# A change to a kernel

A Trainium2 kernel in raw Bass. Each change is traced through the code before it is run; then its result is given, and at the end why.

## The inputs

The reference program's inputs, by name, type and shape:

~~~text
x: float32 [64, 128, 512]
ctx_2048: float32 [64, 128, 512]
L0_attn_Wq: float32 [512, 512]
L0_attn_bq: float32 [512]
L0_attn_Wk: float32 [512, 512]
L0_attn_bk: float32 [512]
L0_attn_Wv: float32 [512, 512]
L0_attn_bv: float32 [512]
L0_attn_Wo: float32 [512, 512]
L0_attn_bo: float32 [512]
L0_xattn_Wi: float32 [1536, 16]
L0_xattn_bi: float32 [16]
L0_xattn_Wf: float32 [1536, 16]
L0_xattn_bf: float32 [16]
L0_xattn_ln_scale: float32 [512]
L0_ffn_select_weight: float32 [8, 512, 8]
L0_ffn_select_mean_diff: float32 [8, 512]
L0_ffn_imp_center: float32 [8]
L0_ffn_imp_slope: float32 [8]
L0_ffn_lora_update: float32 [8, 512, 8]
L0_ffn_lora_degen: float32 [8, 512, 8]
L0_ffn_bias_w: float32 [8, 512]
L0_ffn_debias_w: float32 [8, 512]
~~~

## The kernel

This version passes the check below. Parts that the changes do not touch are left out, as marked.

~~~python
from collections import namedtuple
from contextlib import ExitStack
import concourse.bass as bass
from concourse import mybir
ALU = mybir.AluOpType
ACT = mybir.ActivationFunctionType
AX_X = mybir.AxisListType.X
F32 = mybir.dt.float32
F32R = mybir.dt.float32r
BF16 = mybir.dt.bfloat16
P = 128
NT = 64
E = 512
CH = E // P
H = 16
D = E // H
HD = D + 1
G = 16
GW = 32 + H
TW = P + 4
NX = 8
NR = 8
NW = 2 * NX * NR + NX
NL = NX * NR + NX
LN_EPS = 1e-5
ML_EPS = 1e-6
LAGS = 6
PADS = 5
PEEL = 10
WARM = 62
class Tile:
    def __init__(self, k, regs=None, dma=None, u=None):
        self.k, self.regs, self.dma, self.u = k, regs, dma, u
    def older(self, n):
        return Tile(self.k - n, self.regs, self.dma, self.u)
    def parity(self):
        return self.k % 2
    def real(self):
        return self.regs is not None or 0 <= self.k < NT
    def index(self):
        return self.k if self.u is None else self.u * 2 + self.k
def upto(tile, back=0):
    if tile.regs is None:
        return min(max(tile.k + 1 - back, 0), NT)
    return tile.regs[tile.k + 1 - back]
def upto_quarter(tile, j):
    if tile.regs is None:
        return 4 * tile.k + j + 1
    return tile.regs[("quarter", 4 * tile.k + j + 1)]
def landed(tile, pieces):
    if tile.dma is None:
        return 16 * pieces * (tile.k // 2 + 1)
    return tile.dma[(pieces, tile.k // 2 + 1)]
def stored(tile):
    return 16 * tile.k if tile.dma is None else tile.dma[("out", tile.k)]
def bass_decoder(nc, x, ctx, wq, wk, wv, wo, bqkv, bo, rope, ident, mask_l, mask_r, head_rows,
                 w_gate, b_gate, ln_scale, w_expert, debias, degen, expert_rows, out):
    with ExitStack() as stack:
        def sb(name, shape, dt=F32):
            return stack.enter_context(nc.sbuf_tensor(name, shape, dt))
        def sem(name):
            return stack.enter_context(nc.semaphore(name))
# ... lines 63 to 71 left out
        pair_l = sb("pair_l", [P, P], BF16)
        pair_r = sb("pair_r", [P, P], BF16)
        wg_sb = sb("wg_sb", [P, 3, CH, GW])
        wg_ctx = sb("wg_ctx", [P, CH, GW])
        bg_sb = sb("bg_sb", [GW, 1])
        lns_sb = sb("lns_sb", [P, E])
        wx_sb = sb("wx_sb", [P, CH, NW])
        debias_sb = sb("debias_sb", [P, CH, NX])
        wx_prod = sb("wx_prod", [P, CH, NW])
        wx_shift = sb("wx_shift", [P, NW])
        degen_sb = sb("degen_sb", [NL, E])
        xrow_sb = sb("xrow_sb", [P, 3, NX])
        half_neg = sb("half_neg", [P, H])
        xb = [sb(f"xb{i}", [P, E]) for i in range(2)]
        xr = [sb(f"xr{i}", [P, E]) for i in range(2)]
        x_high = sb("x_high", [P, CH, P], F32R)
        x_low = sb("x_low", [P, CH, P], F32R)
        QT = sb("QT", [P, E])
        KT = sb("KT", [P, E])
        v_sb = sb("v_sb", [P, E])
        VG = sb("VG", [P, 4, CH, D])
        neg_max = sb("neg_max", [P, 4, 4])
        ex = sb("ex", [P, 4, 4, 32])
        PT = sb("PT", [P, 4, 4, 32])
        w_sum = sb("w_sum", [P, 4, 4])
        w_rec = sb("w_rec", [P, 4, 4])
        O_high = sb("O_high", [P, E], F32R)
        O_low = sb("O_low", [P, E], F32R)
        r1 = sb("r1", [P, E])
        st1 = sb("st1", [P, 6])
        mv1 = sb("mv1", [P, 2])
        ve1 = sb("ve1", [P, 1])
        rs1 = sb("rs1", [P, 1])
        x1 = [sb(f"x1_{i}", [P, E]) for i in range(2)]
        cb = [sb(f"cb{i}", [P, E]) for i in range(2)]
        c1 = [sb(f"c1_{i}", [P, H, D]) for i in range(2)]
        x1T = [sb(f"x1T{i}", [P, CH, P]) for i in range(2)]
        cT = [sb(f"cT{i}", [P, CH, P]) for i in range(2)]
        gs = sb("gs", [GW, P])
        g_abs = sb("g_abs", [GW, P])
        g_neg = sb("g_neg", [H, P])
        g_exp = sb("g_exp", [GW, P])
        g_ln = sb("g_ln", [H, P])
        Fs = sb("Fs", [H, P])
        M_row = sb("M_row", [H, P])
# ... lines 117 to 119 left out
        Dx = [sb(f"Dx{i}", [P, 4, CH, P]) for i in range(2)]
        v_dram = nc.dram_tensor("v_rows", (2, P, E), F32, kind="Internal").ap()
        m_dram = nc.dram_tensor("m_rows", (2, H, P), F32, kind="Internal").ap()
        HT = sb("HT", [P, CH, P])
        Hs = sb("Hs", [P, CH, TW])
        h_abs = sb("h_abs", [P, H])
        h_n1 = sb("h_n1", [P, H])
        h_n2 = sb("h_n2", [P, H])
        h_nn = sb("h_nn", [P, H])
        sq = sb("sq", [P, H, D])
        h_var = sb("h_var", [P, H])
        h_ve = sb("h_ve", [P, H])
        h_rs = sb("h_rs", [P, H])
        r2 = sb("r2", [P, E])
        st2 = sb("st2", [P, 6])
        mv2 = sb("mv2", [P, 2])
        ve2 = sb("ve2", [P, 1])
        rs2 = sb("rs2", [P, 1])
        x2 = [sb(f"x2_{i}", [P, E]) for i in range(2)]
        rs2sq = sb("rs2sq", [P, 1])
        x2sq = [sb(f"x2sq{i}", [P, 1]) for i in range(2)]
        x2T = sb("x2T", [P, CH, P])
        fz = sb("fz", [P, 2 * NX * NR])
        fz2 = sb("fz2", [P, NX, NR])
        f_sc = sb("f_sc", [P, NX])
        f_n1 = sb("f_n1", [P, NX])
        f_n2 = sb("f_n2", [P, NX])
        f_n3 = sb("f_n3", [P, NX])
        f_s = sb("f_s", [P, NX])
        f_u = sb("f_u", [P, NX])
        f_v = sb("f_v", [P, NX])
        f_e = sb("f_e", [P, NX])
        f_e1 = sb("f_e1", [P, NX])
        gate = sb("gate", [P, NX])
        g_max = sb("g_max", [P, 1])
        g_key = sb("g_key", [P, NX])
        g_kmax = sb("g_kmax", [P, 1])
        g_rest = [sb(f"g_rest{i}", [P, 1]) for i in range(2)]
        L = sb("L", [P, NL])
        LT = sb("LT", [NL, P])
        y3 = [sb(f"y3_{i}", [P, E]) for i in range(2)]
        st3 = sb("st3", [P, 6])
        mv3 = sb("mv3", [P, 2])
        ve3 = sb("ve3", [P, 1])
        rs3 = sb("rs3", [P, 1])
        nm3 = sb("nm3", [P, 1])
        yo = sb("yo", [P, E])
        quad = stack.enter_context(nc.psum_tensor("quad", [P, 4, 512], F32))
        bank = {i: stack.enter_context(nc.psum_tensor(f"bank{i}", [P, 512], F32)) for i in range(4, 8)}
        once = """const_in w_in bias_step prod_set shift_ps scale_set
            shift_set pads_set high_set low_set center_set mean_set""".split()
        each = """xT_ps xhigh_sb xlow_sb q_ps k_ps v_ps QT_sb KT_sb v_sb xres_sb
            S_ps max_sb sub_sb ex_sb sum_sb rec_sb exn_sb PT_sb
            O_ps Ohigh_sb Olow_sb proj_ps r1_sb st1_sb mv1_sb ve1_sb rs1_sb x1_sb
            x1T_ps x1T_sb cT_ps cT_sb c1_sb gate_ps gs_sb gsum_sb gabs_sb gexp_sb gln_sb
            Fs_sb a_sb M_sb FM_sb aT_ps acol_sb QK_ps HT_ps HT_sb H_ps Hs_sb sq_sb
            habs_sb hn1_sb hn2_sb hnn_sb hvar_sb hve_sb hrs_sb y1_sb y2_sb r2_sb
            st2_sb mv2_sb ve2_sb rs2_sb x2_sb rs2sq_sb
            x2T_ps x2T_sb F_ps fz_sb fz2_sb fn1_sb fn2_sb fn3_sb fs_sb fu_sb fv_sb fe_sb fe1_sb
            gate_sb gmax_sb gkey_sb gkmax_sb oh_sb L_sb LT_ps LT_sb Y_ps y3_sb st3_sb mv3_sb
            ve3_sb rs3_sb nm3_sb yo_sb""".split()
        four = "Dx_sb Dm_sb C_sb".split()
        two = "x_in c_in r_in mb_in v_in".split()
        semaphores = {n: sem(n) for n in once + each + ["y_out", "m_out", "v_out"]}
        semaphores |= {n: [sem(f"{n}{j}") for j in range(4)] for n in four}
        semaphores |= {n: [sem(f"{n}{j}") for j in range(2)] for n in two}
        s = namedtuple("Semaphores", semaphores)(**semaphores)
        w_in = [[Dx[0][:, i].rearrange("p c n -> p (c n)") for i in range(CH)],
                [Dx[1][:, i].rearrange("p c n -> p (c n)") for i in range(CH)],
                [Mb[0][:, 4 * c:4 * c + 4, :].rearrange("p g n -> p (g n)") for c in range(CH)],
                [Mb[1][:, 4 * c:4 * c + 4, :].rearrange("p g n -> p (g n)") for c in range(CH)]]
        bias_in = [t[0:1, :] for t in (y3[0], y3[1], yo)]
        bias_rest = [t[0:1, :] for t in (x1[0], x1[1], x2[0])]
# ... lines 193 to 199 left out
        CONST_IN = 16 * len(consts)
        def flat(t):
            return t[:].rearrange("p w v n -> p (w v n)")
        def chunks(t):
            return t[:].rearrange("p c n -> p (c n)")
        def edge(eng, t, *pairs):
            if t.regs is None:
                for semaphore, back in pairs:
                    eng.wait_ge(semaphore, upto(t, back))
        def steps(eng, step, stop=NT):
            for k in range(PEEL):
                step(Tile(k))
            with eng.Fori(PEEL // 2, stop // 2) as u:
                regs = {k: eng.snap(u * 2 + k) for k in range(-LAGS - 2, 3)}
                dma = {(n, k): eng.snap(u * (16 * n) + 16 * n * k) for n in (1, 4) for k in range(-1, 2)}
                dma |= {("out", k): eng.snap(u * 32 + 16 * k) for k in range(-LAGS, 3)}
                for k in range(2):
                    step(Tile(k, regs, dma, u))
            for k in range(stop, NT + LAGS):
                step(Tile(k))
# ... lines 220 to 222 left out
        def _(sp):
            sp.wait_ge(s.center_set, 1)
            for dst, src in consts:
                sp.dma_start(dst, src).then_inc(s.const_in, 16)
            def load_x(t):
                for w in range(4):
                    rows = xb[t.parity()][32 * w:32 * w + 32, :]
                    sp.dma_start(rows, x_v[t.index(), w]).then_inc(
                        s.x_in[t.parity()], 16)
            def load_res(t):
                sp.dma_start(xr[t.parity()][:], x[t.index()]).then_inc(s.r_in[t.parity()], 16)
            def load_ctx(t):
                sp.dma_start(cb[t.parity()][:], ctx[t.index()]).then_inc(s.c_in[t.parity()], 16)
            def store(t):
                sp.wait_ge(s.yo_sb, upto(t))
                sp.dma_start(out[t.index()], yo[:]).then_inc(s.y_out, 16)
            def spread_M(t):
                sp.wait_ge(s.M_sb, upto(t))
                edge(sp, t, (s.Dx_sb[3], 2))
                sp.dma_start(m_dram[t.parity()], M_row[:]).then_inc(s.m_out, 16)
                sp.wait_ge(s.m_out, stored(t.older(-1)))
                sp.dma_start(Mb[t.parity()][:], m_dram[t.parity()].unsqueeze(0).broadcast_to([P, H, P])).then_inc(
                    s.mb_in[t.parity()], 16)
            def store_v(t):
                sp.wait_ge(s.v_sb, upto(t))
                sp.dma_start(v_dram[t.parity()], v_sb[:]).then_inc(s.v_out, 16)
            def load_VG(t):
                sp.wait_ge(s.v_out, stored(t.older(-1)))
                sp.wait_ge(s.O_ps, upto(t, 1))
                source = v_dram[t.parity()].rearrange("(u m) (h d) -> (m h) u d", m=8, d=D)
                sp.dma_start(VG[:].rearrange("p w c d -> p (w c) d"), source).then_inc(s.v_in[t.parity()], 16)
            load_x(Tile(0))
            load_res(Tile(0))
            load_ctx(Tile(0))
            for n, w in enumerate((wq, wk, wv, wo)):
                for c in range(CH):
                    sp.dma_start(w_in[n][c], w[c * P:(c + 1) * P]).then_inc(s.w_in, 16)
            load_x(Tile(1))
            def step(a):
                n2, n1, c, f = a.older(-2), a.older(-1), a.older(1), a.older(6)
                if n2.real():
                    sp.wait_ge(s.xT_ps, upto(n2, 2))
                    load_x(n2)
                if a.real():
                    store_v(a)
                if n1.real():
                    sp.wait_ge(s.r1_sb, upto(n1, 2))
                    load_res(n1)
                if f.real():
                    store(f)
                if a.real():
                    load_VG(a)
                if c.real():
                    spread_M(c)
                if n1.real():
                    sp.wait_ge(s.c1_sb, upto(n1, 2))
                    load_ctx(n1)
            steps(sp, step, NT - 2)
            sp.wait_ge(s.y_out, 16 * NT)
        @block.tensor
        def _(pe):
            mm = nc.tensor.matmul
            def transposes(dst, src):
                for c in range(CH):
                    last = nc.tensor.transpose(dst[:, c * P:(c + 1) * P], src[:, c * P:(c + 1) * P], id_sb[:])
                return last
            def bias(b, n):
                mm(bank[b][:], ones_bf[:], bias3[:, n * E:(n + 1) * E], start=True, stop=False)
            def product(b, high, low, n, first):
                for c in range(CH):
                    mm(bank[b][:], high[:, c, :], w_high[n][:, c, :], start=first and c == 0, stop=False)
                    mm(bank[b][:], high[:, c, :], w_low[n][:, c, :], start=False, stop=False)
                for c in range(CH):
                    last = mm(bank[b][:], low[:, c, :], w_high[n][:, c, :], start=False, stop=c == CH - 1)
                return last
            def p_xT(t):
                pe.wait_ge(s.x_in[t.parity()], landed(t, 4))
                if t.regs is not None or t.k >= 1:
                    pe.wait_ge(s.x1T_sb, upto(t, 2))
                edge(pe, t, (s.r1_sb, 2), (s.cT_sb, 2))
                transposes(bank[5], xb[t.parity()]).then_inc(s.xT_ps, 1)
            def p_q(t):
                if t.k == 0 and t.regs is None:
                    pe.wait_ge(s.low_set, 4)
                pe.wait_ge(s.xlow_sb, upto(t))
                edge(pe, t, (s.xhigh_sb, 0), (s.QT_sb, 1), (s.fn1_sb, 5))
                bias(4, 0)
                product(4, x_high, x_low, 0, False).then_inc(s.q_ps, 1)
            def p_k(t):
                pe.wait_ge(s.x2T_sb, upto(t, 4))
                edge(pe, t, (s.xhigh_sb, 0), (s.xlow_sb, 0), (s.Hs_sb, 3), (s.y3_sb, 6), (s.LT_sb, 6))
                bias(6, 1)
                product(6, x_high, x_low, 1, False).then_inc(s.k_ps, 1)
            def p_v(t):
                pe.wait_ge(s.acol_sb, upto(t, 2))
                edge(pe, t, (s.xhigh_sb, 0), (s.xlow_sb, 0))
                bias(7, 2)
                product(7, x_high, x_low, 2, False).then_inc(s.v_ps, 1)
            def a_S(t):
                for j in range(4):
                    pe.wait_ge(s.C_sb[j], upto(t, 2))
                edge(pe, t, (s.QT_sb, 0), (s.KT_sb, 0), (s.Ohigh_sb, 1), (s.Olow_sb, 1))
                for w in range(4):
                    rows = slice(32 * w, 32 * w + 32)
# ... lines 327 to 335 left out
            def a_O(t):
                pe.wait_ge(s.pads_set, PADS)
                pe.wait_ge(s.PT_sb, upto(t))
                pe.wait_ge(s.v_in[t.parity()], landed(t, 1))
                edge(pe, t, (s.Hs_sb, 2), (s.sub_sb, 0), *[(s.C_sb[j], 2) for j in range(4)])
                for v in range(4):
                    for w in range(4):
                        for c in range(4):
                            rows = slice(32 * c, 32 * c + 32)
                            last = mm(quad[32 * w:32 * w + 32, c, 32 * v:32 * v + 32], VG[rows, w, v, :],
                                      PT[rows, w, v, :], start=True, stop=True, skip_group_check=True,
                                      tile_position=(32 * c, 32 * w))
                last.then_inc(s.O_ps, 1)
            def a_proj(t):
                pe.wait_ge(s.Olow_sb, upto(t))
                edge(pe, t, (s.Ohigh_sb, 0), (s.cT_sb, 0), (s.xlow_sb, -1), (s.x1T_sb, 1))
                high = O_high[:].rearrange("p (c n) -> p c n", n=P)
                low = O_low[:].rearrange("p (c n) -> p c n", n=P)
                product(5, high, low, 3, True).then_inc(s.proj_ps, 1)
            def m_cT(t):
                pe.wait_ge(s.c_in[t.parity()], landed(t, 1))
                edge(pe, t, (s.xlow_sb, 0), (s.r1_sb, 1), (s.x1T_sb, 1))
                transposes(bank[5], cb[t.parity()]).then_inc(s.cT_ps, 1)
            def m_x1T(t):
                pe.wait_ge(s.x1_sb, upto(t))
                edge(pe, t, (s.cT_sb, 0), (s.xlow_sb, -1), (s.r1_sb, 0))
                transposes(bank[5], x1[t.parity()]).then_inc(s.x1T_ps, 1)
            def m_gate(t):
                pe.wait_ge(s.v_sb, upto(t, -1))
                pe.wait_ge(s.x1T_sb, upto(t))
                edge(pe, t, (s.cT_sb, 0), (s.acol_sb, 1), (s.Hs_sb, 2))
                for n in range(CH):
                    mm(bank[7][0:GW, 0:P], wg_sb[:, 0, n, :], x1T[t.parity()][:, n, :], start=(n == 0),
                       stop=(n == CH - 1), skip_group_check=True, tile_position=(0, 0))
                    last = mm(bank[7][64:64 + GW, 0:P], wg_ctx[:, n, :], cT[t.parity()][:, n, :], start=(n == 0),
                              stop=(n == CH - 1), skip_group_check=True, tile_position=(0, 64))
                last.then_inc(s.gate_ps, 1)
            def m_aT(t):
                pe.wait_ge(s.pads_set, PADS)
                pe.wait_ge(s.FM_sb, upto(t))
                pe.wait_ge(s.HT_sb, upto(t, 1))
                edge(pe, t, (s.gsum_sb, 0), (s.a_sb, 0), (s.HT_sb, 1))
                nc.tensor.transpose(bank[7][:, 0:GW], gs[:], id_sb[0:GW, 0:GW]).then_inc(s.aT_ps, 1)
            def m_QK(t):
                for j in range(3):
                    pe.wait_ge(s.Dm_sb[j], upto(t))
                edge(pe, t, (s.x1T_sb, 0), (s.cT_sb, 0), (s.sub_sb, -1), (s.Ohigh_sb, -1), (s.Olow_sb, -1))
                for n in range(CH):
                    for j in range(4):
                        rows = slice(32 * j, 32 * j + 32)
                        last = mm(quad[:, j, n * P:(n + 1) * P], cT[t.parity()][rows, n, :], x1T[t.parity()][rows, n, :],
                                  start=True, stop=True)
                last.then_inc(s.QK_ps, 1)
            def m_HT(t):
                pe.wait_ge(s.c1_sb, upto(t))
                for j in range(4):
                    pe.wait_ge(s.C_sb[j], upto(t))
                pe.wait_ge(s.gsum_sb, upto(t, -1))
                edge(pe, t, (s.Hs_sb, 1), (s.acol_sb, 0))
                for n in range(CH):
                    for j in range(4):
                        last = mm(bank[7][32 * j:32 * j + 32, n * P:(n + 1) * P], c1[t.parity()][:, 4 * n + j, :],
                                  Dx[t.parity()][:, j, n, :], start=True, stop=True, skip_group_check=True,
                                  tile_position=(0, 32 * j))
                last.then_inc(s.HT_ps, 1)
            def m_H(t):
                pe.wait_ge(s.HT_sb, upto(t))
                pe.wait_ge(s.sub_sb, upto(t, -2))
                edge(pe, t, (s.Hs_sb, 1))
                for n in range(CH):
                    last = mm(quad[:, n, P:P + TW], HT[:, n, :], head_t[:], start=True, stop=True, skip_group_check=True)
                last.then_inc(s.H_ps, 1)
            def x_x2T(t):
                pe.wait_ge(s.x2_sb, upto(t))
                edge(pe, t, (s.Hs_sb, -1), (s.y3_sb, 2), (s.KT_sb, -3), (s.LT_sb, 2))
                transposes(bank[6], x2[t.parity()]).then_inc(s.x2T_ps, 1)
            def x_F(t):
                pe.wait_ge(s.x2T_sb, upto(t))
                pe.wait_ge(s.QT_sb, upto(t, -4))
                edge(pe, t, (s.KT_sb, -4))
                for c in range(CH):
                    last = mm(bank[4][:, 0:NW], x2T[:, c, :], wx_sb[:, c, :], start=(c == 0), stop=(c == CH - 1))
                last.then_inc(s.F_ps, 1)
            def x_LT(t):
                pe.wait_ge(s.L_sb, upto(t))
                pe.wait_ge(s.KT_sb, upto(t, -5))
                edge(pe, t, (s.Hs_sb, -2), (s.y3_sb, 1), (s.x2T_sb, -1))
                nc.tensor.transpose(bank[6][0:NL, 0:P], L[:], id_sb[:]).then_inc(s.LT_ps, 1)
            def x_Y(t):
                pe.wait_ge(s.LT_sb, upto(t))
                pe.wait_ge(s.Hs_sb, upto(t, -3))
                edge(pe, t, (s.x2T_sb, -1), (s.KT_sb, -5))
                mm(bank[6][:], LT[:], degen_sb[:], start=True, stop=True).then_inc(s.Y_ps, 1)
            pe.wait_ge(s.const_in, CONST_IN)
            pe.wait_ge(s.prod_set, 3)
            pe.wait_ge(s.pads_set, PADS)
            for _ in range(WARM):
                mm(bank[5][:, 0:P], ones_bf[:], ones_bf[:], start=True, stop=True)
# ... lines 434 to 481 left out
        def _(act):
            go = nc.scalar.activation
            def p_xT(t):
                act.wait_ge(s.xT_ps, upto(t))
                edge(act, t, (s.q_ps, 1), (s.k_ps, 1), (s.v_ps, 1))
                go(chunks(x_high), bank[5][:], ACT.Copy).then_inc(s.xhigh_sb, 1)
            def p_v(t):
                act.wait_ge(s.v_ps, upto(t))
                if t.regs is not None or t.k >= 1:
                    act.wait_ge(s.v_out, stored(t))
                go(v_sb[:], bank[7][:], ACT.Copy).then_inc(s.v_sb, 1)
            def a_exp(t):
                act.wait_ge(s.sub_sb, upto(t))
                edge(act, t, (s.sum_sb, 1), (s.PT_sb, 1))
                go(flat(ex), flat(ex), ACT.Exp).then_inc(s.ex_sb, 1)
            def a_O(t):
                act.wait_ge(s.O_ps, upto(t))
                edge(act, t, (s.proj_ps, 1))
                go(O_high[:].rearrange("p (g c n) -> p c g n", c=4, n=2),
                   quad[:, :, 0:P].rearrange("p c (g n) -> p c g n", n=2), ACT.Copy).then_inc(s.Ohigh_sb, 1)
            def m_cT(t):
                act.wait_ge(s.cT_ps, upto(t))
                edge(act, t, (s.gate_ps, 2), (s.QK_ps, 2))
                go(chunks(cT[t.parity()]), bank[5][:], ACT.Copy).then_inc(s.cT_sb, 1)
            def m_HT(t):
                act.wait_ge(s.HT_ps, upto(t))
                edge(act, t, (s.H_ps, 1))
                go(chunks(HT), bank[7][:], ACT.Copy).then_inc(s.HT_sb, 1)
            def m_x1T(t):
                act.wait_ge(s.x1T_ps, upto(t))
                edge(act, t, (s.gate_ps, 2), (s.QK_ps, 2))
                go(chunks(x1T[t.parity()]), bank[5][:], ACT.Copy).then_inc(s.x1T_sb, 1)
            def m_gs(t):
                act.wait_ge(s.gate_ps, upto(t))
                edge(act, t, (s.aT_ps, 1))
                go(gs[:], bank[7][0:GW, 0:P], ACT.Identity, bias=bg_sb[:]).then_inc(s.gs_sb, 1)
            def m_softplus(t):
                act.wait_ge(s.gsum_sb, upto(t))
                go(g_abs[32:GW, :], gs[32:GW, :], ACT.Abs).then_inc(s.gabs_sb, 1)
                act.wait_ge(s.gabs_sb, upto(t))
                go(g_exp[32:GW, :], g_abs[32:GW, :], ACT.Exp, scale=-1.0).then_inc(s.gexp_sb, 1)
                edge(act, t, (s.Fs_sb, 1))
                go(g_neg[:], gs[32:GW, :], ACT.Relu, scale=-1.0)
                act.wait_ge(s.gexp_sb, upto(t))
                go(g_ln[:], g_exp[32:GW, :], ACT.Ln, bias=1.0).then_inc(s.gln_sb, 1)
            def m_acol(t):
                act.wait_ge(s.aT_ps, upto(t))
                edge(act, t, (s.hn1_sb, 2), (s.c1_sb, 2))
                go(a_col[t.parity()][:], bank[7][:, 0:GW], ACT.Copy)
                go(eFM[t.parity()][:], bank[7][:, 32:32 + H], ACT.Exp, scale=-1.0).then_inc(s.acol_sb, 1)
            def m_Dx(t, j):
                if j == 2:
                    act.wait_ge(s.mb_in[t.parity()], landed(t, 1))
                    act.wait_ge(s.acol_sb, upto(t))
                    act.wait_ge(s.HT_ps, upto(t, 2))
                for n in range(CH):
                    h = 4 * n + j
                    last = go(Dx[t.parity()][:, j, n, :], Mb[t.parity()][:, h, :], ACT.Exp,
                              bias=a_col[t.parity()][:, h:h + 1], scale=-1.0)
                last.then_inc(s.Dx_sb[j], 1)
            def m_Hs(t):
                act.wait_ge(s.H_ps, upto(t))
                edge(act, t, (s.hn1_sb, 1), (s.y1_sb, 1))
                go(Hs[:], quad[:, :, P:P + TW], ACT.Copy).then_inc(s.Hs_sb, 1)
            def r_abs(t):
                act.wait_ge(s.Hs_sb, upto(t))
                edge(act, t, (s.hn1_sb, 1))
                go(h_abs[:].rearrange("p (c j) -> p c j", j=4), Hs[:, :, P:TW], ACT.Abs).then_inc(s.habs_sb, 1)
            def r_sq(t):
                act.wait_ge(s.Hs_sb, upto(t))
                edge(act, t, (s.hvar_sb, 1))
                go(sq[:].rearrange("p (c j) d -> p c (j d)", j=4), Hs[:, :, 0:P], ACT.Square, scale=float(D) ** -0.5).then_inc(s.sq_sb, 1)
            def x_x2T(t):
                act.wait_ge(s.x2T_ps, upto(t))
                edge(act, t, (s.F_ps, 1))
                go(chunks(x2T), bank[6][:], ACT.Copy).then_inc(s.x2T_sb, 1)
            def x_exp(t):
                act.wait_ge(s.fv_sb, upto(t))
                edge(act, t, (s.fe1_sb, 1))
                go(f_e[:], f_v[:], ACT.Exp, scale=-1.0).then_inc(s.fe_sb, 1)
            def x_LT(t):
                act.wait_ge(s.LT_ps, upto(t))
                edge(act, t, (s.Y_ps, 1))
                go(LT[:], bank[6][0:NL, 0:P], ACT.Copy).then_inc(s.LT_sb, 1)
            def x_yo(t):
                act.wait_ge(s.nm3_sb, upto(t))
                if t.regs is not None or t.k >= 1:
                    act.wait_ge(s.y_out, stored(t))
                go(yo[:], y3[t.parity()][:], ACT.Identity, bias=nm3[:], scale=rs3[:]).then_inc(s.yo_sb, 1)
            nc.scalar.preload_act_table_set("natural_log_exp_and_others")
            act.wait_ge(s.const_in, CONST_IN)
            act.wait_ge(s.w_in, 16 * 4 * CH)
            act.wait_ge(s.scale_set, 1)
            for n in range(4):
                for c in range(CH):
                    last = go(w_high[n][:, c, :], w_in[n][c], ACT.Copy)
                last.then_inc(s.high_set, 1)
            act.wait_ge(s.low_set, 4)
            act.wait_ge(s.pads_set, PADS)
            def step(a):
                b, c, d, e, f, g = [a.older(n) for n in range(1, 7)]
                if a.real():
                    p_xT(a)
                if c.real():
                    m_gs(c)
                    m_softplus(c)
                if g.real():
                    x_LT(g)
                if d.real():
                    m_HT(d)
                if b.real():
                    a_exp(b)
                if d.real():
                    m_Hs(d)
                if b.real():
                    m_cT(b)
                if d.real():
                    r_abs(d)
                    r_sq(d)
                if f.real():
                    x_exp(f)
                if c.real():
                    m_acol(c)
                if b.real():
                    a_O(b)
                if c.real():
                    m_Dx(c, 2)
                    m_Dx(c, 0)
                    m_Dx(c, 1)
                if e.real():
                    x_x2T(e)
                if a.real():
                    p_v(a)
                if c.real():
                    m_Dx(c, 3)
                if g.real():
                    x_yo(g)
                if b.real():
                    m_x1T(b)
            steps(act, step)
        @block.gpsimd
        def _(pool):
            tt = nc.gpsimd.tensor_tensor
            def p_xres(t):
                pool.wait_ge(s.r_in[t.parity()], landed(t, 1))
                pool.wait_ge(s.r1_sb, upto(t, 2))
                tt(xr[t.parity()][:], xr[t.parity()][:], bo_sb[:], ALU.add).then_inc(s.xres_sb, 1)
            def a_scale(t):
                pool.wait_ge(s.rec_sb, upto(t))
                tt(ex[:], ex[:], w_rec[:].unsqueeze(3).broadcast_to([P, 4, 4, 32]), ALU.mult).then_inc(s.exn_sb, 1)
            def m_mask(t, j):
                pool.wait_ge(s.pads_set, PADS)
                pool.wait_ge(s.Dx_sb[j], upto(t))
                nc.gpsimd.affine_select(Dx[t.parity()][:, j], Dx[t.parity()][:, j], compare_op=ALU.is_ge, fill=0.0, base=0,
                                        pattern=[[0, CH], [1, P]],
                                        channel_multiplier=-1).then_inc(s.Dm_sb[j], 1)
            def m_c1(t):
                pool.wait_ge(s.acol_sb, upto(t))
                pool.wait_ge(s.c_in[t.parity()], landed(t, 1))
                pool.wait_ge(s.HT_ps, upto(t, 2))
                tt(c1[t.parity()][:, :, 0:D - 1], cb[t.parity()][:].rearrange("p (h d) -> p h d", d=D)[:, :, 0:D - 1],
                   a_col[t.parity()][:, 16:16 + H].unsqueeze(2).broadcast_to([P, H, D - 1]),
                   ALU.subtract).then_inc(s.c1_sb, 1)
            def r_pow(t):
                pool.wait_ge(s.hve_sb, upto(t))
                edge(pool, t, (s.y1_sb, 1))
                tt(h_rs[:], h_ve[:], half_neg[:], ALU.pow).then_inc(s.hrs_sb, 1)
            def r_y2(t):
                pool.wait_ge(s.y1_sb, upto(t))
                tt(r2[:], r2[:], lns_sb[:], ALU.mult).then_inc(s.y2_sb, 1)
            def r_r2(t):
                pool.wait_ge(s.y2_sb, upto(t))
                pool.wait_ge(s.x1_sb, upto(t, -1))
                tt(r2[:], r2[:], x1[t.parity()][:], ALU.add).then_inc(s.r2_sb, 1)
            def rsqrt(t, ve, rs, ve_sem, rs_sem, used):
                pool.wait_ge(ve_sem, upto(t))
                edge(pool, t, (used, 1))
                tt(rs[:], ve[:], half_neg[:, 0:1], ALU.pow).then_inc(rs_sem, 1)
            def r_nn(t):
                pool.wait_ge(s.pads_set, PADS)
                pool.wait_ge(s.hn1_sb, upto(t))
                nc.gpsimd.tensor_scalar(h_n2[:], h_n1[:], ML_EPS, 1e18, ALU.add, ALU.min).then_inc(s.hn2_sb, 1)
                pool.wait_ge(s.hn2_sb, upto(t))
                edge(pool, t, (s.hve_sb, 1))
                tt(h_nn[:], h_n2[:], h_n2[:], ALU.mult).then_inc(s.hnn_sb, 1)
            def x_score(t):
                pool.wait_ge(s.fn3_sb, upto(t))
                tt(f_s[:], f_sc[:], f_n3[:], ALU.mult).then_inc(s.fs_sb, 1)
                pool.wait_ge(s.fs_sb, upto(t))
                tt(f_u[:], f_s[:], xrow_sb[:, 0, :], ALU.subtract).then_inc(s.fu_sb, 1)
                pool.wait_ge(s.fu_sb, upto(t))
                edge(pool, t, (s.fe_sb, 1))
                tt(f_v[:], f_u[:], xrow_sb[:, 1, :], ALU.mult).then_inc(s.fv_sb, 1)
            def x_nm(t):
                edge(pool, t, (s.yo_sb, 1))
                pool.wait_ge(s.pads_set, PADS)
                pool.wait_ge(s.rs3_sb, upto(t))
                nc.gpsimd.tensor_scalar(nm3[:], mv3[:, 0:1], rs3[:], -1.0, ALU.mult, ALU.mult).then_inc(s.nm3_sb, 1)
            pool.wait_ge(s.const_in, CONST_IN)
            nc.gpsimd.memset(half_neg[:], -0.5).then_inc(s.pads_set, 1)
            for i in range(2):
                last = nc.gpsimd.memset(c1[i][:], 1.0)
            last.then_inc(s.pads_set, 1)
            tt(wg_ctx[:], wg_sb[:, 1], wg_sb[:, 2], ALU.add).then_inc(s.mean_set, 1)
            for j in range(4):
                pool.wait_ge(s.mean_set, 1 + j)
                place = wg_ctx[32 * j:32 * j + 32].rearrange("p c n -> p (c n)")[:, 16 + j:CH * GW:GW + 4]
                nc.gpsimd.memset(place, 1.0 / D).then_inc(s.mean_set, 1)
            pool.wait_ge(s.mean_set, 5)
            pool.wait_ge(s.pads_set, PADS)
            pool.wait_ge(s.high_set, 4)
            for c in range(CH):
                last = tt(w_low[3][:, c, :], w_in[3][c], w_high[3][:, c, :], ALU.subtract)
            last.then_inc(s.low_set, 1)
            def step(a):
                b, c, d, e, f = [a.older(n) for n in range(1, 6)]
                if d.real():
                    r_r2(d)
                if c.real():
                    m_mask(c, 0)
                    m_mask(c, 1)
                if b.real():
                    rsqrt(b, ve1, rs1, s.ve1_sb, s.rs1_sb, s.x1_sb)
                if c.real():
                    m_mask(c, 3)
                if a.real():
                    p_xres(a)
                    a_scale(a)
                if d.real():
                    rsqrt(d, ve2, rs2, s.ve2_sb, s.rs2_sb, s.x2_sb)
                if e.real():
                    x_score(e)
                if c.real():
                    r_nn(c)
                if b.real():
                    m_c1(b)
                if c.real():
                    r_pow(c)
                if f.real():
                    rsqrt(f, ve3, rs3, s.ve3_sb, s.rs3_sb, s.yo_sb)
                    x_nm(f)
                if c.real():
                    r_y2(c)
                if b.real():
                    m_mask(b, 2)
            steps(pool, step)
        @block.vector
        def _(dve):
            tt = nc.vector.tensor_tensor
            ts = nc.vector.tensor_scalar
            stt = nc.vector.scalar_tensor_tensor
            red = nc.vector.tensor_reduce
            def turn(dst, b, order):
                return nc.vector.transpose(dst[:].rearrange(order + " -> p h g n", h=H, n=2), bank[b][:])
            def p_QT(t):
                dve.wait_ge(s.q_ps, upto(t))
                edge(dve, t, (s.S_ps, 1))
                turn(QT, 4, "p (g h n)").then_inc(s.QT_sb, 1)
            def p_KT(t):
                dve.wait_ge(s.k_ps, upto(t))
                edge(dve, t, (s.S_ps, 1))
                turn(KT, 6, "p (g n h)").then_inc(s.KT_sb, 1)
            def p_low(t):
                dve.wait_ge(s.xhigh_sb, upto(t))
                edge(dve, t, (s.q_ps, 1), (s.k_ps, 1), (s.v_ps, 1))
                tt(chunks(x_low), bank[5][:], chunks(x_high), ALU.subtract).then_inc(s.xlow_sb, 1)
            scores = quad[:, :, 0:P].rearrange("p w (v n) -> p w v n", n=32)
            def a_max(t):
                dve.wait_ge(s.S_ps, upto(t))
                red(neg_max[:], scores, AX_X, ALU.max, negate=True).then_inc(s.max_sb, 1)
            def a_sub(t):
                dve.wait_ge(s.max_sb, upto(t))
                edge(dve, t, (s.PT_sb, 1))
                tt(ex[:], scores, neg_max[:].unsqueeze(3).broadcast_to([P, 4, 4, 32]), ALU.add).then_inc(s.sub_sb, 1)
            def a_sum(t):
                dve.wait_ge(s.ex_sb, upto(t))
                red(w_sum[:], ex[:], AX_X, ALU.add).then_inc(s.sum_sb, 1)
            def a_rec(t):
                dve.wait_ge(s.sum_sb, upto(t))
                edge(dve, t, (s.exn_sb, 1))
                nc.vector.reciprocal(w_rec[:], w_sum[:]).then_inc(s.rec_sb, 1)
            def a_PT(t):
                dve.wait_ge(s.exn_sb, upto(t))
                edge(dve, t, (s.O_ps, 1))
                nc.vector.transpose(flat(PT), flat(ex)).then_inc(s.PT_sb, 1)
            def a_low(t):
                dve.wait_ge(s.Ohigh_sb, upto(t))
                edge(dve, t, (s.proj_ps, 1))
                tt(O_low[:].rearrange("p (g c n) -> p c g n", c=4, n=2),
                   quad[:, :, 0:P].rearrange("p c (g n) -> p c g n", n=2),
                   O_high[:].rearrange("p (g c n) -> p c g n", c=4, n=2), ALU.subtract).then_inc(s.Olow_sb, 1)
            def norm_stats(t, r, st, mv, ve, st_sem, mv_sem, ve_sem):
                edge(dve, t, (ve_sem, 1))
                nc.vector.bn_stats(st[:], r[:]).then_inc(st_sem, 1)
                dve.wait_ge(s.pads_set, PADS)
                dve.wait_ge(st_sem, upto(t))
                nc.vector.bn_aggr(mv[:], st[:]).then_inc(mv_sem, 1)
                dve.wait_ge(mv_sem, upto(t))
                ts(ve[:], mv[:, 1:2], LN_EPS, None, ALU.add).then_inc(ve_sem, 1)
            def a_r1(t):
                dve.wait_ge(s.proj_ps, upto(t))
                dve.wait_ge(s.xres_sb, upto(t))
                tt(r1[:], bank[5][:], xr[t.parity()][:], ALU.add).then_inc(s.r1_sb, 1)
            def a_stats(t):
                dve.wait_ge(s.r1_sb, upto(t))
                edge(dve, t, (s.rs1_sb, 1))
                norm_stats(t, r1, st1, mv1, ve1, s.st1_sb, s.mv1_sb, s.ve1_sb)
            def a_x1(t):
                dve.wait_ge(s.rs1_sb, upto(t))
                edge(dve, t, (s.r2_sb, 2), (s.x1T_ps, 2))
                ts(x1[t.parity()][:], r1[:], mv1[:, 0:1], rs1[:], ALU.subtract, ALU.mult).then_inc(s.x1_sb, 1)
            def m_gsum(t):
                dve.wait_ge(s.gs_sb, upto(t))
                tt(gs[:], bank[7][64:64 + GW, 0:P], gs[:], ALU.add).then_inc(s.gsum_sb, 1)
            def m_scan(t):
                dve.wait_ge(s.gln_sb, upto(t))
                nc.vector.tensor_tensor_scan(Fs[:], g_neg[:], g_ln[:], 0.0, ALU.add,
                                             ALU.add).then_inc(s.Fs_sb, 1)
                dve.wait_ge(s.Fs_sb, upto(t))
                tt(gs[0:H, :], gs[0:H, :], Fs[:], ALU.add).then_inc(s.a_sb, 1)
                dve.wait_ge(s.a_sb, upto(t))
                if t.regs is not None or t.k >= 1:
# ... lines 804 to 808 left out
            def m_C(t, j):
                dve.wait_ge(s.QK_ps, upto(t))
                dve.wait_ge(s.Dm_sb[j], upto(t))
                stt(out=Dx[t.parity()][:, j], in0=quad[:, j, :].rearrange("p (c n) -> p c n", n=P),
                    scalar=float(D) ** -0.5, in1=Dx[t.parity()][:, j], op0=ALU.mult, op1=ALU.mult).then_inc(s.C_sb[j], 1)
            def r_norm(t):
                dve.wait_ge(s.habs_sb, upto(t))
                dve.wait_ge(s.acol_sb, upto(t))
                edge(dve, t, (s.hn2_sb, 1))
                tt(h_n1[:], h_abs[:], eFM[t.parity()][:], ALU.max).then_inc(s.hn1_sb, 1)
            def quads(t):
                return t[:].rearrange("p (c j) -> p c j", j=4)
            def r_var(t):
                dve.wait_ge(s.sq_sb, upto(t))
                red(h_var[:], sq[:], AX_X, ALU.add).then_inc(s.hvar_sb, 1)
                dve.wait_ge(s.hvar_sb, upto(t))
                dve.wait_ge(s.hnn_sb, upto(t))
                edge(dve, t, (s.hrs_sb, 1))
                stt(out=h_ve[:], in0=h_nn[:], scalar=ML_EPS, in1=h_var[:], op0=ALU.mult, op1=ALU.add).then_inc(s.hve_sb, 1)
            def r_y(t):
                dve.wait_ge(s.hrs_sb, upto(t))
                dve.wait_ge(s.x2_sb, upto(t, 1))
                tt(r2[:].rearrange("p (c j d) -> p c j d", j=4, d=D),
                   Hs[:, :, 0:P].rearrange("p c (j d) -> p c j d", d=D),
                   quads(h_rs).unsqueeze(3).broadcast_to([P, CH, 4, D]), ALU.mult).then_inc(s.y1_sb, 1)
            def r_stats(t):
                dve.wait_ge(s.r2_sb, upto(t))
                edge(dve, t, (s.rs2_sb, 1))
                norm_stats(t, r2, st2, mv2, ve2, s.st2_sb, s.mv2_sb, s.ve2_sb)
            def r_x2(t):
                dve.wait_ge(s.rs2_sb, upto(t))
                tt(rs2sq[:], rs2[:], rs2[:], ALU.mult).then_inc(s.rs2sq_sb, 1)
                dve.wait_ge(s.y3_sb, upto(t, 2))
                edge(dve, t, (s.x2T_ps, 2))
                ts(x2[t.parity()][:], r2[:], mv2[:, 0:1], rs2[:], ALU.subtract, ALU.mult)
                dve.wait_ge(s.rs2sq_sb, upto(t))
                ts(x2sq[t.parity()][:], mv2[:, 1:2], rs2sq[:], float(E), ALU.mult, ALU.mult).then_inc(s.x2_sb, 1)
            nw = NX * NR
            def x_shift(t):
                dve.wait_ge(s.F_ps, upto(t))
                edge(dve, t, (s.L_sb, 1), (s.fn2_sb, 1))
                tt(fz[:], bank[4][:, 0:2 * nw], wx_shift[:, 0:2 * nw], ALU.subtract).then_inc(s.fz_sb, 1)
                stt(out=f_n1[:], in0=bank[4][:, 2 * nw:NW], scalar=-2.0, in1=wx_shift[:, 2 * nw:NW],
                    op0=ALU.mult, op1=ALU.add).then_inc(s.fn1_sb, 1)
            def x_choose(t):
                dve.wait_ge(s.fz_sb, upto(t))
                tt(fz2[:], fz[:, 0:nw].rearrange("p (n r) -> p n r", r=NR),
                   fz[:, 0:nw].rearrange("p (n r) -> p n r", r=NR), ALU.mult).then_inc(s.fz2_sb, 1)
                dve.wait_ge(s.fn1_sb, upto(t))
                dve.wait_ge(s.x2_sb, upto(t))
                ts(f_n2[:], f_n1[:], x2sq[t.parity()][:], None, ALU.add).then_inc(s.fn2_sb, 1)
                dve.wait_ge(s.fz2_sb, upto(t))
                red(f_sc[:], fz2[:], AX_X, ALU.add)
                dve.wait_ge(s.fn2_sb, upto(t))
                nc.vector.reciprocal(f_n3[:], f_n2[:]).then_inc(s.fn3_sb, 1)
            def x_gate(t):
                dve.wait_ge(s.fe_sb, upto(t))
                ts(f_e1[:], f_e[:], 1.0, None, ALU.add).then_inc(s.fe1_sb, 1)
                dve.wait_ge(s.fe1_sb, upto(t))
# ... lines 868 to 884 left out
            def x_y3(t):
                dve.wait_ge(s.Y_ps, upto(t))
                dve.wait_ge(s.x2_sb, upto(t))
                edge(dve, t, (s.yo_sb, 2))
                stt(out=y3[t.parity()][:], in0=x2[t.parity()][:], scalar=g_rest[t.parity()][:], in1=bank[6][:],
                    op0=ALU.mult, op1=ALU.add).then_inc(s.y3_sb, 1)
            def x_stats(t):
                dve.wait_ge(s.y3_sb, upto(t))
                edge(dve, t, (s.rs3_sb, 1))
                norm_stats(t, y3[t.parity()], st3, mv3, ve3, s.st3_sb, s.mv3_sb, s.ve3_sb)
            nc.vector.memset(bg_sb[:], 0.0).then_inc(s.center_set, 1)
            nc.vector.memset(bias3[:], 0.0)
            nc.vector.memset(ones_f[:], 1.0).then_inc(s.pads_set, 1)
            nc.vector.memset(ones_bf[:], 1.0).then_inc(s.pads_set, 1)
            nc.vector.memset(pair_l[:], 0.0).then_inc(s.center_set, 1)
            nc.vector.memset(pair_r[:], 0.0).then_inc(s.center_set, 1)
            nc.vector.memset(head_t[:], 0.0).then_inc(s.center_set, 1)
            dve.wait_ge(s.center_set, 4)
            def pairs(t, rows, n):
                if t is pair_l:
                    return t[rows, :].rearrange("p (g h n) -> p g h n", h=H, n=2)[:, :, :, n]
                return t[rows, :].rearrange("p (g n h) -> p g n h", h=H, n=2)[:, :, n, :]
# ... lines 907 to 921 left out
            nc.vector.tensor_copy(head_t[:, P:TW], id_sb[:, D - 1:P:D])
            tt(head_t[:, 0:P], head_t[:, 0:P], id_sb[:], ALU.add).then_inc(s.pads_set, 1)
            dve.wait_ge(s.w_in, 16 * 4 * CH)
            for c in range(CH):
# ... lines 926 to 1007 left out
def kernel(**inputs):
# ... lines 1009 to 1018 left out
    cos2, sin2 = np.concatenate([cos, cos], 1), np.concatenate([-sin, sin], 1)
    scale = D ** -0.5
    rope = np.stack([cos2 * scale, sin2 * scale, cos2, sin2], 1).astype(np.float32)
    row_i, col_i = np.arange(P) % 8, np.arange(4 * P) % 8
    mask_l, mask_r = np.zeros((P, P)), np.zeros((P, 4 * P))
# ... lines 1024 to 1030 left out
    def flat(a):
        return a.transpose(1, 0, 2).reshape(E, NX * NR)
    def gate_rows(a_i, a_f):
        rows = np.zeros((GW, a_i.shape[1]), a_i.dtype)
        rows[0:H], rows[32:GW] = a_i, a_f
        return rows
# ... lines 1037 to 1057 left out
    for name, a in arrays.items():
        a = np.ascontiguousarray(a)
        ins[f"in_{name}"] = a
        args[name] = nc.dram_tensor(f"in_{name}", a.shape, mybir.dt.from_np(a.dtype), kind="ExternalInput").ap()
    out = nc.dram_tensor("out_dram", (NT, P, E), F32, kind="ExternalOutput").ap()
# ... lines 1063 to 1065 left out
~~~

## The check

Each version is built for the chip and then run in the instruction-level simulator with its race detector on. The run must end, and the outputs must be finite and agree with the reference within bounds. A version can fail by a data race, a semaphore race, a deadlock, NaN or inf, wrong values, a read of memory that it has not written, or a refusal by the build. The simulator fills memory that was never written with NaN and refuses most reads of bytes that still belong to an earlier tile.

## Change 1, to the kernel above

~~~diff
--- before.py
+++ after.py
@@ -25,7 +25,7 @@
 LN_EPS = 1e-5
 ML_EPS = 1e-6
 LAGS = 6
-PADS = 5
+PADS = 4
 PEEL = 10
 WARM = 62
 class Tile:
@@ -81,7 +81,6 @@
         wx_shift = sb("wx_shift", [P, NW])
         degen_sb = sb("degen_sb", [NL, E])
         xrow_sb = sb("xrow_sb", [P, 3, NX])
-        half_neg = sb("half_neg", [P, H])
         xb = [sb(f"xb{i}", [P, E]) for i in range(2)]
         xr = [sb(f"xr{i}", [P, E]) for i in range(2)]
         x_high = sb("x_high", [P, CH, P], F32R)
@@ -101,6 +100,7 @@
         st1 = sb("st1", [P, 6])
         mv1 = sb("mv1", [P, 2])
         ve1 = sb("ve1", [P, 1])
+        ln1 = sb("ln1", [P, 1])
         rs1 = sb("rs1", [P, 1])
         x1 = [sb(f"x1_{i}", [P, E]) for i in range(2)]
         cb = [sb(f"cb{i}", [P, E]) for i in range(2)]
@@ -129,11 +129,13 @@
         sq = sb("sq", [P, H, D])
         h_var = sb("h_var", [P, H])
         h_ve = sb("h_ve", [P, H])
+        h_ln = sb("h_ln", [P, H])
         h_rs = sb("h_rs", [P, H])
         r2 = sb("r2", [P, E])
         st2 = sb("st2", [P, 6])
         mv2 = sb("mv2", [P, 2])
         ve2 = sb("ve2", [P, 1])
+        ln2 = sb("ln2", [P, 1])
         rs2 = sb("rs2", [P, 1])
         x2 = [sb(f"x2_{i}", [P, E]) for i in range(2)]
         rs2sq = sb("rs2sq", [P, 1])
@@ -161,6 +163,7 @@
         st3 = sb("st3", [P, 6])
         mv3 = sb("mv3", [P, 2])
         ve3 = sb("ve3", [P, 1])
+        ln3 = sb("ln3", [P, 1])
         rs3 = sb("rs3", [P, 1])
         nm3 = sb("nm3", [P, 1])
         yo = sb("yo", [P, E])
@@ -170,14 +173,14 @@
             shift_set pads_set high_set low_set center_set mean_set""".split()
         each = """xT_ps xhigh_sb xlow_sb q_ps k_ps v_ps QT_sb KT_sb v_sb xres_sb
             S_ps max_sb sub_sb ex_sb sum_sb rec_sb exn_sb PT_sb
-            O_ps Ohigh_sb Olow_sb proj_ps r1_sb st1_sb mv1_sb ve1_sb rs1_sb x1_sb
+            O_ps Ohigh_sb Olow_sb proj_ps r1_sb st1_sb mv1_sb ve1_sb ln1_sb rs1_sb x1_sb
             x1T_ps x1T_sb cT_ps cT_sb c1_sb gate_ps gs_sb gsum_sb gabs_sb gexp_sb gln_sb
             Fs_sb a_sb M_sb FM_sb aT_ps acol_sb QK_ps HT_ps HT_sb H_ps Hs_sb sq_sb
-            habs_sb hn1_sb hn2_sb hnn_sb hvar_sb hve_sb hrs_sb y1_sb y2_sb r2_sb
-            st2_sb mv2_sb ve2_sb rs2_sb x2_sb rs2sq_sb
+            habs_sb hn1_sb hn2_sb hnn_sb hvar_sb hve_sb hln_sb hrs_sb y1_sb y2_sb r2_sb
+            st2_sb mv2_sb ve2_sb ln2_sb rs2_sb x2_sb rs2sq_sb
             x2T_ps x2T_sb F_ps fz_sb fz2_sb fn1_sb fn2_sb fn3_sb fs_sb fu_sb fv_sb fe_sb fe1_sb
             gate_sb gmax_sb gkey_sb gkmax_sb oh_sb L_sb LT_ps LT_sb Y_ps y3_sb st3_sb mv3_sb
-            ve3_sb rs3_sb nm3_sb yo_sb""".split()
+            ve3_sb ln3_sb rs3_sb nm3_sb yo_sb""".split()
         four = "Dx_sb Dm_sb C_sb".split()
         two = "x_in c_in r_in mb_in v_in".split()
         semaphores = {n: sem(n) for n in once + each + ["y_out", "m_out", "v_out"]}
@@ -377,8 +380,6 @@
                 edge(pe, t, (s.gsum_sb, 0), (s.a_sb, 0), (s.HT_sb, 1))
                 nc.tensor.transpose(bank[7][:, 0:GW], gs[:], id_sb[0:GW, 0:GW]).then_inc(s.aT_ps, 1)
             def m_QK(t):
-                for j in range(3):
-                    pe.wait_ge(s.Dm_sb[j], upto(t))
                 edge(pe, t, (s.x1T_sb, 0), (s.cT_sb, 0), (s.sub_sb, -1), (s.Ohigh_sb, -1), (s.Olow_sb, -1))
                 for n in range(CH):
                     for j in range(4):
@@ -568,6 +569,20 @@
                 if t.regs is not None or t.k >= 1:
                     act.wait_ge(s.y_out, stored(t))
                 go(yo[:], y3[t.parity()][:], ACT.Identity, bias=nm3[:], scale=rs3[:]).then_inc(s.yo_sb, 1)
+            def rsqrt(t, ve, ln, rs, ve_sem, ln_sem, rs_sem, used):
+                act.wait_ge(ve_sem, upto(t))
+                go(ln[:], ve[:], ACT.Ln).then_inc(ln_sem, 1)
+                act.wait_ge(ln_sem, upto(t))
+                edge(act, t, (used, 1))
+                go(rs[:], ln[:], ACT.Exp, scale=-0.5).then_inc(rs_sem, 1)
+            def n_1(t):
+                rsqrt(t, ve1, ln1, rs1, s.ve1_sb, s.ln1_sb, s.rs1_sb, s.x1_sb)
+            def n_h(t):
+                rsqrt(t, h_ve, h_ln, h_rs, s.hve_sb, s.hln_sb, s.hrs_sb, s.y1_sb)
+            def n_2(t):
+                rsqrt(t, ve2, ln2, rs2, s.ve2_sb, s.ln2_sb, s.rs2_sb, s.x2_sb)
+            def n_3(t):
+                rsqrt(t, ve3, ln3, rs3, s.ve3_sb, s.ln3_sb, s.rs3_sb, s.yo_sb)
             nc.scalar.preload_act_table_set("natural_log_exp_and_others")
             act.wait_ge(s.const_in, CONST_IN)
             act.wait_ge(s.w_in, 16 * 4 * CH)
@@ -591,6 +606,8 @@
                     m_HT(d)
                 if b.real():
                     a_exp(b)
+                if e.real():
+                    n_2(e)
                 if d.real():
                     m_Hs(d)
                 if b.real():
@@ -606,10 +623,15 @@
                     a_O(b)
                 if c.real():
                     m_Dx(c, 2)
+                if d.real():
+                    n_h(d)
+                if c.real():
                     m_Dx(c, 0)
                     m_Dx(c, 1)
                 if e.real():
                     x_x2T(e)
+                if g.real():
+                    n_3(g)
                 if a.real():
                     p_v(a)
                 if c.real():
@@ -617,6 +639,7 @@
                 if g.real():
                     x_yo(g)
                 if b.real():
+                    n_1(b)
                     m_x1T(b)
             steps(act, step)
         @block.gpsimd
@@ -642,10 +665,6 @@
                 tt(c1[t.parity()][:, :, 0:D - 1], cb[t.parity()][:].rearrange("p (h d) -> p h d", d=D)[:, :, 0:D - 1],
                    a_col[t.parity()][:, 16:16 + H].unsqueeze(2).broadcast_to([P, H, D - 1]),
                    ALU.subtract).then_inc(s.c1_sb, 1)
-            def r_pow(t):
-                pool.wait_ge(s.hve_sb, upto(t))
-                edge(pool, t, (s.y1_sb, 1))
-                tt(h_rs[:], h_ve[:], half_neg[:], ALU.pow).then_inc(s.hrs_sb, 1)
             def r_y2(t):
                 pool.wait_ge(s.y1_sb, upto(t))
                 tt(r2[:], r2[:], lns_sb[:], ALU.mult).then_inc(s.y2_sb, 1)
@@ -653,10 +672,6 @@
                 pool.wait_ge(s.y2_sb, upto(t))
                 pool.wait_ge(s.x1_sb, upto(t, -1))
                 tt(r2[:], r2[:], x1[t.parity()][:], ALU.add).then_inc(s.r2_sb, 1)
-            def rsqrt(t, ve, rs, ve_sem, rs_sem, used):
-                pool.wait_ge(ve_sem, upto(t))
-                edge(pool, t, (used, 1))
-                tt(rs[:], ve[:], half_neg[:, 0:1], ALU.pow).then_inc(rs_sem, 1)
             def r_nn(t):
                 pool.wait_ge(s.pads_set, PADS)
                 pool.wait_ge(s.hn1_sb, upto(t))
@@ -666,11 +681,11 @@
                 tt(h_nn[:], h_n2[:], h_n2[:], ALU.mult).then_inc(s.hnn_sb, 1)
             def x_score(t):
                 pool.wait_ge(s.fn3_sb, upto(t))
+                pool.wait_ge(s.fe_sb, upto(t, 1))
                 tt(f_s[:], f_sc[:], f_n3[:], ALU.mult).then_inc(s.fs_sb, 1)
                 pool.wait_ge(s.fs_sb, upto(t))
                 tt(f_u[:], f_s[:], xrow_sb[:, 0, :], ALU.subtract).then_inc(s.fu_sb, 1)
                 pool.wait_ge(s.fu_sb, upto(t))
-                edge(pool, t, (s.fe_sb, 1))
                 tt(f_v[:], f_u[:], xrow_sb[:, 1, :], ALU.mult).then_inc(s.fv_sb, 1)
             def x_nm(t):
                 edge(pool, t, (s.yo_sb, 1))
@@ -678,7 +693,6 @@
                 pool.wait_ge(s.rs3_sb, upto(t))
                 nc.gpsimd.tensor_scalar(nm3[:], mv3[:, 0:1], rs3[:], -1.0, ALU.mult, ALU.mult).then_inc(s.nm3_sb, 1)
             pool.wait_ge(s.const_in, CONST_IN)
-            nc.gpsimd.memset(half_neg[:], -0.5).then_inc(s.pads_set, 1)
             for i in range(2):
                 last = nc.gpsimd.memset(c1[i][:], 1.0)
             last.then_inc(s.pads_set, 1)
@@ -700,30 +714,22 @@
                 if c.real():
                     m_mask(c, 0)
                     m_mask(c, 1)
-                if b.real():
-                    rsqrt(b, ve1, rs1, s.ve1_sb, s.rs1_sb, s.x1_sb)
-                if c.real():
                     m_mask(c, 3)
                 if a.real():
                     p_xres(a)
                     a_scale(a)
-                if d.real():
-                    rsqrt(d, ve2, rs2, s.ve2_sb, s.rs2_sb, s.x2_sb)
                 if e.real():
                     x_score(e)
                 if c.real():
                     r_nn(c)
                 if b.real():
                     m_c1(b)
-                if c.real():
-                    r_pow(c)
+                if b.real():
+                    m_mask(b, 2)
+                if c.real():
+                    r_y2(c)
                 if f.real():
-                    rsqrt(f, ve3, rs3, s.ve3_sb, s.rs3_sb, s.yo_sb)
                     x_nm(f)
-                if c.real():
-                    r_y2(c)
-                if b.real():
-                    m_mask(b, 2)
             steps(pool, step)
         @block.vector
         def _(dve):
~~~

### Trace

1. Hunks in order.
- `PADS` goes from 5 to 4; `half_neg` and its memset, one `pads_set` increment, are removed.
- New SBUF tensors `ln1`, `ln2`, `ln3` [128,1] and `h_ln` [128,16]; new semaphores `ln1_sb`, `hln_sb`, `ln2_sb`, `ln3_sb`.
- PE `m_QK` loses its waits on `Dm_sb[0..2]`.
- ACT gains `rsqrt` (Ln, then Exp with scale -0.5) as `n_1`, `n_h`, `n_2`, `n_3`, placed in its step.
- Pool loses `r_pow` and `rsqrt`; the `fe_sb` wait of `x_score` moves to the top and becomes unconditional.
- Pool's step is reordered: `m_mask(b, 2)` now comes before `r_y2(c)`, and `x_nm(f)` comes last.

2. Does `PADS = 4` match? Printed increments before the change: `half_neg`, `c1`, `ones_f`, `ones_bf`, `head_t`, which makes 5. Removing one leaves 4, so `wait_ge(s.pads_set, 4)` is met only by all four. No printed line still names `half_neg`.

3. Are the new operands legal and written? Ln and Exp run on ScalarE between SBUF tensors. The Trainium skill, ScalarE: Activation LUTs, states that `natural_log_exp_and_others` holds both functions, and the kernel preloads that set. Each `ln` is written by Ln, and `act.wait_ge(ln_sem, upto(t))` holds Exp until that write completes. `ve` is a variance plus 1e-5, or `h_nn*1e-6 + h_var` with `h_nn` at least 1e-12, so the argument is positive. Semaphores: about 100 in `once` and `each`, 3, 12 and 10 more, under the 256 on the core, of which some are reserved. Register keys run from -8 to 2; `x_score(e)` with k-4 asks `regs[-4]` or `regs[-3]`, both present.

4. Numbering. Pool names tiles one step earlier than ACT: Pool step A has b=A-1 to f=A-5, and ACT step A has b=A-1 to g=A-6. The new calls are `n_2(A-4)`, `n_h(A-3)`, `n_3(A-6)`, `n_1(A-1)`. The PE and DVE steps are left out, so only orders forced by printed waits are used below.

5. Does `n_2` sit in a cycle? In ACT step A it comes after `m_HT(A-3)` and `a_exp(A-1)` and before `m_Hs(A-3)`. It waits on `ve2_sb` for tile A-4.
- `ve2(A-4)` needs `r2_sb(A-4)`, from `r_r2(d)` at the head of Pool step A-1.
- `r_r2` needs `r_y2(A-4)` from Pool step A-2, which needs `n_h(A-4)` from ACT step A-1. It also needs `x1_sb` up to tile A-3, from `n_1(A-3)` in ACT step A-2. Both lie in earlier steps.
- Later ACT work that needs `rs2`: `x_x2T(A-4)`, further down the same step.
For A=4: tile 0, `r_r2(0)` in Pool step 3, `n_h(0)` in ACT step 3. The printed chain points backwards only.

6. Does `n_h` sit in a cycle? `n_h(A-3)` comes between `m_Dx(A-2, 2)` and `m_Dx(A-2, 0)`. It waits on `hve_sb`, which needs `sq_sb` (earlier in the step) and `hnn_sb`, from `r_nn(c)` in Pool step A-1. Ahead of that on Pool come `m_mask(A-3, 0/1/3)`, `a_scale(A-1)` and `x_score(A-5)`.
- The masks need `Dx` from ACT step A-1.
- `a_scale(A-1)` needs `a_exp(A-1)`, early in ACT step A.
- `x_score(A-5)` waits on `fe_sb` up to tile A-6, from `x_exp(f)` in ACT step A-1.
After `r_nn`, Pool runs `m_c1(A-2)` (needs `m_acol`, earlier), `m_mask(A-2, 2)` (needs `m_Dx(c, 2)`, just ahead of `n_h`) and then `r_y2(A-3)`. The move of the mask ahead of `r_y2` fits this order. On the last tile, 63, `n_h` runs in ACT step 66 and `r_y2` in Pool step 65, both inside NT+LAGS=70.

7. Does `n_3` sit in a cycle? `n_3(A-6)` needs `y3(A-6)`, hence `x_Y(A-6)`, which waits on `LT_sb` (from `x_LT(g)`, early) and `Hs_sb` `upto(t, -3)`, tile A-3 (from `m_Hs(d)`, earlier in the step). Pool's `x_nm` for tile A-6 closes Pool step A-1, after `r_y2(A-3)`, which needs `n_h`. `n_h` precedes `n_3`, which precedes `x_yo(g)`. For tile 63: ACT step 69, Pool step 68. The order is consistent. One constraint: `p_v(A)` now follows `n_3`, so a PE wait on `v_sb` for tile A (`m_gate(A-1)`) ahead of `x_Y(A-6)` would hang. The PE order is left out.

8. `n_1(A-1)` directly precedes `m_x1T(A-1)`. It needs `proj(A-1)` through `a_O` and `a_low`, earlier in the step. In the old code this rsqrt stood in Pool step A after `m_mask(A-2, 1)` and before `m_mask(A-2, 3)`; now it also follows `m_Dx(c, 3)` and `x_yo`. Neither of those waits on `x1(A-1)`.

9. Overwrites of the small tensors, inside the loop where `edge` emits nothing.
- `rs1(t)` against `a_x1(t-1)`: ACT's `m_x1T(t-1)` waited on `x1T_ps`, behind `x1_sb(t-1)`.
- `h_rs(t)` against `r_y(t-1)`: `n_2(t-1)` earlier in the step waited on `ve2`, behind `r2`, `y2`, `y1(t-1)`.
- `rs2(t)`: `x_x2T(t-1)` waited on `x2T_ps`, behind `x2_sb`, which the last `ts` of `r_x2` raises. The first `ts` carries no increment; DVE's queue is in order, and `r_y(t)` also waits on `x2_sb`.
- `rs3(t)`: `x_yo(t-1)` is an earlier ACT read, covered by `act.wait_ge(ln_sem, upto(t))` ahead of the Exp, and it waited on `nm3_sb`, which covers Pool's read.
- `ln(t)` against Exp(t-1): the same waits on downstream semaphores lie behind `rs_sem(t-1)`.
- DVE rewriting `ve1`, `ve2`, `ve3`, `h_ve` after Ln(t-1): `r1(t)` lies behind ACT's `a_O(t)`; `ve2(t)` behind `n_h(t)`; `ve3(t)` behind `x_LT(t)`; `h_ve(t)` behind `r_sq(t)`. Each of those is issued after ACT's `ln_sem` wait for t-1, so these close.

10. What did the `Dm_sb` waits of `m_QK(t)` guard? `m_QK` writes `quad[:, j, n*P:(n+1)*P]`, all of banks 0 to 3. It never touches `Dx`, and `m_C` keeps its own `dve.wait_ge(s.Dm_sb[j], upto(t))`. The waits also carried order. `Dm(t, 2)` lies behind ACT's `m_Dx(t, 2)` in step t+2, which follows `a_O(t+1)`, the read of `quad[:, :, 0:P]`, and `m_Hs(t-1)`, the read of `quad[:, :, P:P+TW]`. The matching line is `edge(pe, t, ..., (s.Ohigh_sb, -1), (s.Olow_sb, -1))`, and `edge` emits only `if t.regs is None`. For tiles from steps 0 to 9 and the tail it orders `m_QK` after both readers of O(t+1).

11. Inside `Fori` (step 10 onward), `m_QK` now carries no wait at all. Its inputs `x1T(t)` and `cT(t)` are covered if `m_gate(t)` precedes it, and `m_acol(t)` lies well before. The readers of O(t+1) in `quad` are `a_O(t+1)` on ACT and `a_low(t+1)` on DVE. The printed lines show no semaphore path from the old waits to DVE's `a_low(t+1)`: it runs after `Ohigh_sb`, beside `m_Dx`. The only unconditional printed wait on it is `pe.wait_ge(s.Olow_sb, upto(t))` in `a_proj`. The -1 edges put `m_QK(t)` after O(t+1), so the passing code needs `a_proj(t+1)` ahead of `m_QK(t)` on PE, or a left-out equivalent. That wait implies `Ohigh_sb(t+1)` through `a_low`, and `a_O(t+1)` comes after `m_Hs(t-1)` on ACT's FIFO. For t=20: `Olow_sb` ≥ 22 covers `a_O(21)`. `m_Hs(19)` is also covered by `a_O`'s position, with `r_abs(19)` having waited on `Hs_sb` before it.

12. `x_score`: `fe_sb` `upto(t, 1)` is 0 for tile 0 and t afterwards. It now orders the `f_v` write after `x_exp(t-1)` on every trip.

13. Weighing. No printed line gives a certain fault. The riskiest new access is `m_QK`'s unguarded write of `quad` in the loop, closed by `pe.wait_ge(s.Olow_sb, upto(t))` in `a_proj`. Next comes a possible hang from the new ACT waits against the left-out PE and DVE orders, then Ln/Exp accuracy. The forecast is a pass, with a race on `quad` the likeliest alternative.

Verdict before the run: it passes the check (chance of passing: 57 in 100).

### Result

The version failed with a data race.

~~~text
RaceCondition: Single-core race (core 0)
WRITE(x1_1) without proper synchronization with prior op READ(x1_1) which is Pool instruction #133, but this WRITE is only synchronized with Pool instructions through #132.
Prior Instruction I-6133 :  PL TensorTensor wait:S[x1_sb]>=R[Pool_tmp_6130] out=[dt.float32@r2_set:[[512, 128], [1, 512]]] in=[dt.float32@r2_set:[[512, 128], [1, 512]], dt.float32@x1_1_set:[[512, 128], [1, 512]]] op=AluOpType.add  update:S[r2_sb]++1
Current Instruction I-7519 : DVE TensorScalarPtr wait:S[rs1_sb]>=R[DVE_tmp_7405] out=[dt.float32@x1_1_set:[[512, 128], [1, 512]]] in=[dt.float32@r1_set:[[512, 128], [1, 512]], dt.float32@mv1_set:[[2, 128], [1, 1]], dt.float32@rs1_set:[[1, 128], [1, 1]]] op0=AluOpType.subtract reverse0=False op1=AluOpType.mult reverse1=False apply_transpose=False is_tensor_scalar_addr=False is_scalar_tensor_tensor=False is_tensor_tensor_scan=False negate_second_output=False  update:S[x1_sb]++1
~~~

## Trying a fix

The DVE write I-7519 is `a_x1(t)`, waiting only on `rs1_sb`. The Pool read I-6133, Pool instruction #133, is `r_r2(t-2)`, raising `r2_sb`; both touch `x1_1`. The DVE is ordered only through Pool #132. `edge(dve, t, (s.r2_sb, 2), ...)` emits nothing inside `Fori`. Before, Pool step t+1 ran `r_r2(t-2)`, then raised `rs1_sb` for t, so that wait covered the read. Moving this to ACT's `n_1` removed the order: `n_2(t-3)` in ACT step t+1 covers only `r_r2(t-3)`. A repair can wait for `r2_sb` through tile t-2 in every form of `a_x1`. The write itself is the place: a wait on ACT would delay `rs1_sb` too. `x1T_ps` stays an edge, since `m_x1T(t-2)` precedes `n_1(t)`. No other printed edge shows this slip.

~~~diff
--- before.py
+++ after.py
@@ -795,5 +795,6 @@
             def a_x1(t):
                 dve.wait_ge(s.rs1_sb, upto(t))
-                edge(dve, t, (s.r2_sb, 2), (s.x1T_ps, 2))
+                dve.wait_ge(s.r2_sb, upto(t, 2))
+                edge(dve, t, (s.x1T_ps, 2))
                 ts(x1[t.parity()][:], r1[:], mv1[:, 0:1], rs1[:], ALU.subtract, ALU.mult).then_inc(s.x1_sb, 1)
             def m_gsum(t):
~~~

The loop now waits for `r2_sb` to count tile t-2, so the Pool read precedes the write. `r_r2(t-2)` needs only `x1_sb` through t-1 and `y2_sb(t-2)`, and peeled tiles already carry this wait, so a deadlock is unlikely; the register keys are in range. The remaining risk is another loop order that the Pool rsqrt lent through left-out lines, or `m_QK` on `quad`, whose order rests on the likely place of `a_proj`. A pass is favoured. Chance of passing: 83 in 100.

The patched version passed the check.

The run confirms that the wait for `r2_sb` in `a_x1` closes the reported race and that no further fault stops the simulator; the patched version was not run on a chip. It cures the fault and keeps the change. Given up is only freedom for `a_x1(t)` to run ahead of `r_r2(t-2)`, an order that the passing kernel already imposed. The same wait ahead of Exp in `n_1` would also serve, but would hold ACT's queue. `m_QK`'s order on `quad` still rests on left-out lines.

## Why change 1 failed

The rule is that a semaphore raised by a compute instruction carries the earlier compute work of the queue that raises it, and what that queue had waited for. The old `rs1_sb` came from Pool, so it stood behind all earlier Pool work; from ACT it carries, of Pool's work, only what ACT itself has waited for. That queue order was the loop's sole printed protection of `r_r2`'s read of `x1`.

The Trainium skill, Trainium Architecture — The Big Picture, states that engines synchronize only through semaphores, so on a chip a late `r_r2` could add tile t's `x1` into tile t-2's residual (not run).

The trace in hindsight. No step checked the overwrite of `x1`. Step 9 took up the small tensors and asked who overwrites `rs`, `ln` and `ve`. It did not ask what the consumers of `rs1_sb` write. Step 8 came close: it placed the old rsqrt "after `m_mask(A-2, 1)`" but did not mention `r_r2(d)`, which heads that Pool step. Setting this beside the `edge`-only `(s.r2_sb, 2)` in `a_x1` would have shown the lost order. Step 13's forecast of a pass was therefore wrong, and it named the `quad` write as the riskiest access when the lost order was on `x1`.

Step 4's "Pool names tiles one step earlier than ACT" is wrong about the letters: they name the same tiles on both engines. Three of the rsqrt calls move one letter later on ACT (d to e, c to d, f to g), and the one for `ve1` stays at b, tile A-1. Step 3's "about 100" is 112, total 137, still under the 256 on the core, of which some are reserved. Step 13 called the `quad` write "closed", though step 11 rested that on an unprinted PE order. The patched version leaves `m_QK` without its `Dm_sb` waits and passes; no race on `quad` was reported.

To carry over. When the instruction that raises a semaphore moves to another engine, list what preceded it on the old engine's queue, and what that queue had waited for, and check the accesses that follow each wait against those earlier reads and writes. Look first at waits such as `edge` that vanish inside the loop.
